# A change to a kernel

A Trainium2 kernel in raw Bass. Each change is traced through the code before it is run; then its result is given, and at the end why.

## The inputs

From the reference program:

~~~python
kernel_name = 'mk_adaln_d1_jaxref_r8_2e1a45'
~~~

The reference program's inputs, by name, type and shape:

~~~text
L0_attn_hidden_states: float32 [1, 1024, 512]
L0_attn_w_qkv: float32 [512, 6144]
L0_attn_w_o: float32 [4096, 512]
L0_ffn_gate_qweight: int32 [64, 1376]
L0_ffn_gate_scales: float16 [4, 1376]
L0_ffn_gate_zeros: int32 [4, 172]
L0_ffn_up_qweight: int32 [64, 1376]
L0_ffn_up_scales: float16 [4, 1376]
L0_ffn_up_zeros: int32 [4, 172]
L0_ffn_down_qweight: int32 [172, 512]
L0_ffn_down_scales: float16 [11, 512]
L0_ffn_down_zeros: int32 [11, 64]
L0_c: float32 [1, 512]
L0_wmod: float32 [512, 3072]
~~~

## The kernel

This version passes the check below. Parts that the changes do not touch are left out, as marked.

~~~python
import numpy as np
import concourse.bass as bass
from concourse import mybir
F32 = mybir.dt.float32
F32R = mybir.dt.float32r
F16 = mybir.dt.float16
I32 = mybir.dt.int32
ALU = mybir.AluOpType
ACT = mybir.ActivationFunctionType
P = 128
S = 1024
H = 512
NH, NKV, D = 32, 8, 128
G = NH // NKV
NT = S // P
KT = H // P
HALF = 512
INTER = 1376
PACK = 8
NC_FULL, C_LAST = INTER // P, INTER % P
NCH = NC_FULL + 1
ROWS = P // PACK
MASKED = 1.0e30
EPS = 1e-5
PAIRS = NKV // 2
UNITS = 2 * NT
BLOCKS = NT * (NT + 1)
A, B = 0, 1
GATE_BANK = 3
MOD_BANK = 6
T_BANK, O_BANK, M_BANK = 4, 6, 7
USES = ([("q", A, g) for g in range(G - 1)] + [("k", A, 0), ("v", A, 0), ("v", B, 0), ("q", A, G - 1)]
        + [("q", A, g) for g in range(G)] + [("q", B, g) for g in range(G)] + [("k", B, 0)]
        + [("q", B, g) for g in range(G)])
NU = len(USES)
RING = 4
LAG = 2
NORM_PARTS = [[slice(0, 4), slice(4, 8)], [slice(0, 8)]]
NORM_PARTS_BEFORE = [0, 2]
FINB = 4
XNB = 4
LNF = 4
PT = 3
USE_QA1, USE_QB0, USE_KB, USE_QB1 = 7, 11, 15, 16
HEAD_GROUPS = ([("q", A, g, 0) for g in range(G - 1)]
               + [("k", A, 0, 0), ("v", A, 0, 0), ("v", A, 1, 0), ("q", A, G - 1, 0), ("v", A, 2, 0), ("v", A, 3, 0),
                  ("k", A, 0, 1)] + [("v", A, t, 0) for t in range(4, NT)])
HEAD_USES = [USES.index((kind, A, 0 if kind == "v" else n)) for kind, _hd, n, _half in HEAD_GROUPS]
HEAD_BANKS = (4, 5, 6)
SCORES_AFTER = [5, 7, 8, 9]
FILL = {}
for _i in range(G):
    FILL[(A, _i)] = [(int(_i == 0), ("q", A, _i, 1), USE_QA1 + _i)]
    FILL[(A, G + _i)] = [(0, ("q", B, _i, 0), USE_QB0 + _i)]
    FILL[(B, _i)] = [(int(_i == 0), ("q", B, _i, 1), USE_QB1 + _i)]
FILL[(A, NT - 1)] += [(2, ("k", B, 0, 0), USE_KB), (4, ("k", B, 0, 1), USE_KB)]
WO_AFTER = [9, 10, 11, 12]
WO_SLOTS = {(B, 0, 2): [0, 1], (B, 1, 0): [2], (B, 1, 1): [3]}
GROUPS = HEAD_GROUPS + [f[1] for hd in range(2) for i in range(NT) for f in FILL.get((hd, i), [])]
NG = len(GROUPS)
LAST_GROUP = []
for _u, (_k, _hd, _g) in enumerate(USES):
    _of = [n for n, (k, hd, m, half) in enumerate(GROUPS)
           if k == _k and (k == "v" or hd == _hd) and (k != "q" or m == _g)]
    if _k == "q":
        _of = [_of[0 if _u < USE_QA1 or _u in range(USE_QB0, USE_KB) else 1]]
    LAST_GROUP.append(max(_of))
def group_index(kind, hd, n, half):
    return GROUPS.index((kind, hd, n, half))
def block_index(hd, i, s):
    return hd * (BLOCKS // 2) + i * (i + 1) // 2 + s
def score_slots(hd, i):
    if hd == A and i == NT - 1:
        return [5, 6, 7, 7]
    return {0: [0, 0, 0, 0], 1: [0, 0, 1, 2], 4: [0, 1, 3, 4], 5: [0, 1, 3, 4], 6: [0, 2, 3, 5]}.get(i, [0, 1, 2, 3])
def wo_slot(hd, i):
    return i + 1
def slots(i):
    return range(i + 1 + LAG)
def uses_of(unit):
    return sorted({f[2] for f in FILL.get(unit, [])}) if unit else []
def next_unit(hd, i):
    if i + 1 < NT:
        return hd, i + 1
    return (B, 0) if hd == A else None
def group_bank(n):
    return HEAD_BANKS[n % len(HEAD_BANKS)] if n < len(HEAD_GROUPS) else M_BANK
def product_bank(n):
    return M_BANK if n < UNITS - 1 else 0
def score_width(i):
    return (i + 1) * P if i < 4 else (i + 1) * P // 2
def build(nc, x_in, w_qkv, w_o, qw, sc, zr, c_in, w_mod, sqrt_dist, head_table, ident_in, shift_in, out):
    at = [((nc.sbuf_base if not callable(nc.sbuf_base) else nc.sbuf_base()) + 63) // 64 * 64]
    def place(name, shape, dtype, offset=None):
        size = int(np.prod(shape[1:])) * mybir.dt.size(dtype)
        where = at[0] if offset is None else offset
        if offset is None:
            at[0] += (size + 31) // 32 * 32
        return nc.alloc_sbuf_tensor_at(name, shape, dtype, offset=where)
    x = place("x", [P, NT, H], F32)
    h_hi = place("h_hi", [P, KT, S], F32R)
# ... lines 102 to 144 left out
    wmod = place("wmod", [P, 3, KT, H], F32)
# ... lines 146 to 149 left out
    silu_b = place("silu_b", [P, KT, P], F32)
# ... lines 151 to 153 left out
    wmod2 = place("wmod2", [P, 3, KT, H], F32, base)
# ... lines 155 to 159 left out
    ln_f2 = place("ln_f2", [P, LNF, HALF], F32, ln_f2_at)
    xn2 = place("xn2", [P, XNB, H], F32, ln_f2_at - XNB * H * 4)
# ... lines 162 to 191 left out
    ps = nc.alloc_psum_tensor("ps", [P, 8, 512], F32)
    def r32(ap):
        return ap.bitcast(F32)
    sem = lambda name: nc.alloc_semaphore(name)
# ... lines 196 to 199 left out
    mod_loaded = [sem(f"mod_loaded{m}") for m in range(6)]
# ... lines 201 to 216 left out
    ln_f_done = sem("ln_f_done")
# ... lines 218 to 228 left out
    proj_done = sem("proj_done")
    proj_hi = sem("proj_hi")
    proj_split = sem("proj_split")
    s_done = sem("s_done")
# ... lines 233 to 243 left out
    y_done = sem("y_done")
    x_added = sem("x_added")
# ... lines 246 to 265 left out
    def alone(eng):
        eng.sem_inc(waits_passed, 1)
    def o_parts(n):
        return (o_hi, o_lo) if n < UNITS - 1 else (last_o_hi, last_o_lo)
    def d_parts(c):
        return (d_hi[:, c % 2, :], d_lo[:, c % 2, :]) if c < NCH - 1 else (last_d_hi, last_d_lo)
    W3 = w_qkv.rearrange("(k p) n -> p k n", p=P)
    def use_columns(u, it):
        kind, hd, g = USES[u]
        if kind == "q":
            return it * (2 * G * D) + (hd * G + g) * D
        return it * (2 * D) + (NH * D + (NKV * D if kind == "v" else 0) + hd * D)
    def h_lo_done(n, k):
        if n == 0:
            return h_lo_dve, k + 1
        return (h_lo_pool, k // 2 + 1) if k % 2 else (h_lo_dve, 2 * KT + k // 2 + 1)
    LN_BANK = lambda half, f: half * KT + f
    block = nc.Block()
    with block:
        @block.sync
        def _(sp):
            for t in range(NT):
                sp.dma_start(x[:, t, :], x_in[t * P:(t + 1) * P, :]).then_inc(x_in_sem[t], 16)
            wm = w_mod.rearrange("(k p) (m n) -> p m k n", p=P, m=6)
            sp.dma_start(table[:, :, :, :, :], head_table).then_inc(consts_loaded, 16)
            sp.dma_start(sdist[:, :], sqrt_dist).then_inc(consts_loaded, 16)
            with sp.Fori(0, PAIRS) as it:
                def load_wo(hd):
                    sp.wait_ge(wo_ready, (it * 2 + hd) * G + 1)
                    alone(sp)
                    rows = bass.ds(it * (2 * G * D) + hd * G * D, G * D)
                    sp.dma_start(wo_raw[:, :, :], w_o[rows, :].rearrange("(g p) n -> p g n", p=P)
                                 ).then_inc(wo_loaded, 16)
                for u in range(NU):
                    slot = u % RING
                    sp.wait_ge(w_ready, it * NU + (u + 1))
                    alone(sp)
                    sp.dma_start(w_raw[:, slot, :, :], W3[:, :, bass.ds(use_columns(u, it), P)]
                                 ).then_inc(w_loaded[slot], 16)
                    if u == 2:
                        load_wo(A)
                    if u == USE_QA1 + G:
                        load_wo(B)
            sp.wait_ge(s_done, PAIRS * UNITS * G)
            for j, m in enumerate((4, 3, 5)):
                sp.dma_start(wmod2[:, j, :, :], wm[:, m, :, :]).then_inc(mod_loaded[m], 16)
            sp.wait_ge(proj_done, PAIRS * NG + 1)
            sp.wait_ge(wo_ready, PAIRS * 2 * G + 1)
            sp.dma_start(shifts[:, :], shift_in).then_inc(shifts_loaded, 16)
            def load_gu(c, par, width, count):
                sp.wait_ge(wf_ready, count)
                alone(sp)
                for m in range(2):
                    cols = bass.ds(c * P, width)
                    for k in range(KT):
                        src = qw[m][k * ROWS:(k + 1) * ROWS, cols]
                        sp.dma_start(q4[:, par, m, k, 0:width],
# ... lines 323 to 334 left out
            def load_down(c):
                par, rows = c % 2, (ROWS if c < NC_FULL else C_LAST // PACK)
                sp.dma_start(qd[0:rows * PACK, par, :],
                             qw[2][c * ROWS:c * ROWS + rows, :].unsqueeze(1).to_broadcast([rows, PACK, H])
                             ).then_inc(d_loaded[par], 16)
                sp.dma_start(sd[:, par, :], sc[2][c:c + 1, :].to_broadcast([P, H])
                             ).then_inc(d_loaded[par], 16)
                sp.dma_start(zd[:, par, :], zr[2][c:c + 1, :].to_broadcast([P, H // PACK])
                             ).then_inc(d_loaded[par], 16)
            sp.wait_ge(x_added, PAIRS * UNITS + 1)
            for c in range(NCH):
                if c >= 2:
# ... lines 347 to 354 left out
        def _(pool):
            pool.sem_inc(w_ready, RING)
            def layer_norm(n, ln_f, half):
                for k in range(half * KT + 1, (half + 1) * KT, 2):
                    tok, f = slice(k // KT * HALF, (k // KT + 1) * HALF), k % KT
                    pool.wait_ge(h_hi_done, n * 2 * KT + k + 1)
                    pool.tensor_tensor(h_lo[:, f, tok], ln_f[:, k % LNF, :], r32(h_hi[:, f, tok]),
                                       ALU.subtract).then_inc(h_lo_pool, 1)
            with pool.Fori(0, PAIRS) as it:
                def scale_wo(hd, g):
                    pool.wait_ge(wo_loaded, it * 32 + (hd + 1) * 16)
                    pool.tensor_tensor(wo_raw[:, g, :], wo_raw[:, g, :], gate_a[:, :], ALU.mult
                                       ).then_inc(wo_scaled, 1)
                def split_use(u):
                    slot = u % RING
                    pool.wait_ge(w_loaded[slot], it * (NU // RING * 16) + (u // RING + 1) * 16)
                    pool.wait_ge(proj_done, it * NG + (LAST_GROUP[u - RING] + 2 if u >= RING else 1))
                    alone(pool)
                    pool.tensor_scalar(w_hi[:, slot, :, :], w_raw[:, slot, :, :], 1.0, 1.0, ALU.mult, ALU.mult
                                       ).then_inc(w_hi_done, 1)
                    pool.wait_ge(w_hi_done, it * NU + (u + 1))
                    pool.tensor_tensor(w_lo[:, slot, :, :], w_raw[:, slot, :, :], r32(w_hi[:, slot, :, :]),
                                       ALU.subtract).then_inc(w_ready, 1)
                def normalise(hd, i, g):
                    pool.wait_ge(inv_ready, it * (UNITS * G) + ((hd * NT + i) * G + g + 1))
                    alone(pool)
                    rows = probs[:, i % 2, g, 0:(i + 1) * P]
                    pool.tensor_scalar(rows, rows, inv[:, i % 2, g:g + 1], 1.0, ALU.mult, ALU.mult
                                       ).then_inc(normed, 1)
# ... lines 384 to 402 left out
            def lo_weights(n, m, par, width):
                pool.wait_ge(wf_hi, n + 1)
                pool.tensor_tensor(gu_lo[:, par, m, :, 0:width],
                                   wf[:, m, 0:KT * width].rearrange("p (k n) -> p k n", k=KT),
                                   r32(gu_hi[:, par, m, :, 0:width]), ALU.subtract).then_inc(wf_split, 1)
            def lo_activation(n, c, half, width):
                pool.wait_ge(act_hi, n + 1)
                tok = slice(half * HALF, (half + 1) * HALF)
                pool.tensor_tensor(t_lo[0:width, c, tok], act2[0:width, half, :], r32(t_hi[0:width, c, tok]),
                                   ALU.subtract).then_inc(act_split, 1)
# ... lines 413 to 415 left out
            def ffn_chunk(c, par, width, following):
                if following:
                    for m in range(2):
                        lo_weights((c + 1) * 2 + m, m, 1 - par, following)
                else:
                    lo_down(0)
                for half in range(2):
                    lo_activation(c * 2 + half, c, half, width)
            def lo_down(c):
                n = P if c < NC_FULL else C_LAST
                pool.wait_ge(wf_hi, 2 * NCH + c + 1)
                hi, lo = d_parts(c)
                pool.tensor_tensor(lo[0:n, :], wf[0:n, c % 2, :], r32(hi[0:n, :]), ALU.subtract
                                   ).then_inc(wf_split, 1)
# ... lines 430 to 435 left out
        def _(act):
# ... lines 437 to 439 left out
            for j, m in enumerate((1, 0)):
                act.dma_start(wmod[:, j, :, :], wm[:, m, :, :]).then_inc(mod_loaded[m], 16)
            act.wait_ge(c_loaded, 16)
            nc.scalar.activation(c_tmp[:, 0, :], c_col[:, :], ACT.Exp, scale=-1.0).then_inc(silu_exp, 1)
            def move_row(n, rows):
                act.wait_ge(mod_row_done, n + 1)
                nc.scalar.activation(rows[0:1, n % 2, :], ps[0:1, 4 + n % 2, :], ACT.Copy).then_inc(mod_row_moved, 1)
            def square_root(part, tiles):
                act.wait_ge(var_ready, part + 1)
                nc.scalar.activation(std[:, tiles], moments[:, tiles, 1], ACT.Sqrt, bias=eps_col[:, 0:1]
                                     ).then_inc(std_ready, 1)
            def layer_norm(n, scale_col, bias_col, ln_f, between=(None, None)):
                for k in range(2 * KT):
                    half, f = k // KT, k % KT
                    if f == 0 and between[half]:
                        between[half]()
                    if k == 0:
                        act.wait_ge(cols_ready, n + 1)
                    act.wait_ge(xn_moved, n * NT + (half + 1) * (NT // 2))
                    if k >= LNF:
                        act.wait_ge(*h_lo_done(n, k - LNF))
                    nc.scalar.activation(ln_f[:, k % LNF, :], ps[:, LN_BANK(half, f), :], ACT.Identity,
                                         scale=mod_cols[:, scale_col, f:f + 1],
                                         bias=mod_cols[:, bias_col, f:f + 1]).then_inc(ln_f_done, 1)
            move_row(0, mod_rows)
            square_root(0, NORM_PARTS[0][0])
            act.wait_ge(x_in_sem[NT - 1], 16)
            act.dma_start(wmod[:, 2, :, :], wm[:, 2, :, :]).then_inc(mod_loaded[2], 16)
            move_row(1, mod_rows)
            square_root(1, NORM_PARTS[0][1])
            layer_norm(0, 0, 1, ln_f)
            with act.Fori(0, PAIRS) as it:
                def project_hi(kind, hd, n, half):
                    G_i = group_index(kind, hd, n, half)
                    act.wait_ge(proj_done, it * NG + (G_i + 2))
                    bank = ps[:, group_bank(G_i), :]
                    tok = slice(half * HALF, (half + 1) * HALF)
                    if kind == "q":
                        ins = nc.scalar.activation(q_hi[:, n, tok], bank, ACT.Copy,
                                                   scale=consts[:, 0, hd, n:n + 1])
                    elif kind == "k":
                        ins = nc.scalar.activation(k_hi[:, tok], bank, ACT.Copy)
                    else:
                        ins = nc.scalar.activation(v_hi[:, :, n, :],
                                                   bank[:, 0:2 * D].rearrange("p (a d) -> p a d", a=2), ACT.Copy)
                    ins.then_inc(proj_hi, 1)
                def exponential(hd, i, g):
                    n = (hd * NT + i) * G + g
                    act.wait_ge(shift_ready, it * (UNITS * G) + (n + 1))
                    rows = probs[:, i % 2, g, 0:(i + 1) * P]
                    nc.scalar.activation(rows, rows, ACT.Exp, scale=consts[:, 2, hd, g:g + 1],
                                         bias=shift[:, i % 2, g:g + 1],
                                         accum_out=rowsum[:, i % 2, g:g + 1]).then_inc(exp_done, 1)
                def split_wo_hi(hd, g):
                    act.wait_ge(y_done, it * UNITS + (hd * NT + 1))
                    act.wait_ge(wo_scaled, it * (2 * G) + (hd * G + g + 1))
                    nc.scalar.activation(wo_hi[:, g, :], wo_raw[:, g, :], ACT.Copy).then_inc(wo_hi_done, 1)
                act.wait_ge(head_consts, it + 1)
                for j, grp in enumerate(HEAD_GROUPS):
                    project_hi(*grp)
                    if j - 1 in SCORES_AFTER:
                        exponential(A, 0, SCORES_AFTER.index(j - 1))
                    if j in WO_AFTER:
                        split_wo_hi(A, WO_AFTER.index(j))
                for hd in range(2):
                    for i in range(NT):
                        nxt = next_unit(hd, i)
                        waiting = []
                        for s in slots(i):
                            if s <= i:
                                b = block_index(hd, i, s)
                                act.wait_ge(t_done, it * BLOCKS + (b + 2))
                                act.wait_ge(pv_done, it * BLOCKS + (b + 1))
                                nc.scalar.activation(pt_hi[:, b % PT, :], ps[:, T_BANK + b % 2, :], ACT.Copy
                                                     ).then_inc(pt_hi_done, 1)
                            for g in waiting:
                                exponential(*nxt, g)
                            waiting = [g for g in range(G) if nxt and score_slots(hd, i)[g] == s]
                            for slot, grp, _u in FILL.get((hd, i), []):
                                if slot == s:
                                    project_hi(*grp)
                            for g in WO_SLOTS.get((hd, i, s), []):
                                split_wo_hi(hd, g)
                        for g in waiting:
                            exponential(*nxt, g)
                        n = hd * NT + i
                        act.wait_ge(pv_done, it * BLOCKS + (block_index(hd, i, i) + 1 + PT))
                        if n < UNITS - 1:
                            act.wait_ge(y_done, it * UNITS + (n + 1))
                        nc.scalar.activation(o_parts(n)[0][:, :], ps[:, O_BANK, :], ACT.Copy
                                             ).then_inc(o_hi_done, 1)
            def hi_weights(n, m, par, width):
                act.wait_ge(wf_ready, n + 5)
                if n >= 4:
                    act.wait_ge(up_done, n // 2 * 2 - 2)
                nc.scalar.activation(gu_hi[:, par, m, :, 0:width],
                                     wf[:, m, 0:KT * width].rearrange("p (k n) -> p k n", k=KT), ACT.Copy
                                     ).then_inc(wf_hi, 1)
            def ffn_chunk(c, par, width, following):
                for half in range(2):
                    n = c * 2 + half
                    act.wait_ge(gate_done, n + 1)
                    if n >= 1:
                        act.wait_ge(silu_done, n)
                    nc.scalar.activation(sig[0:width, :], ps[0:width, 2 * (n % 4), :], ACT.Sigmoid
                                         ).then_inc(sig_done, 1)
                    if half == 0 and following:
                        for m in range(2):
                            hi_weights((c + 1) * 2 + m, m, 1 - par, following)
                    elif half == 0:
                        hi_down(0)
                    act.wait_ge(act_ready, n + 1)
                    nc.scalar.activation(t_hi[0:width, c, half * HALF:(half + 1) * HALF],
                                         act2[0:width, half, :], ACT.Copy).then_inc(act_hi, 1)
            def hi_down(c):
                n = P if c < NC_FULL else C_LAST
                act.wait_ge(wf_ready, 4 + 2 * NCH + c + 1)
                if 2 <= c < NCH - 1:
                    act.wait_ge(d_used, c - 1)
                nc.scalar.activation(d_parts(c)[0][0:n, :], wf[0:n, c % 2, :], ACT.Copy).then_inc(wf_hi, 1)
            move_row(2, mod_rows2)
            square_root(2, NORM_PARTS[1][0])
            move_row(3, mod_rows2)
            layer_norm(1, 2, 3, ln_f2, (lambda: hi_weights(0, 0, 0, P), lambda: hi_weights(1, 1, 0, P)))
            for c in range(NC_FULL):
                ffn_chunk(c, c % 2, P, P if c + 1 < NC_FULL else C_LAST)
            ffn_chunk(NC_FULL, 0, C_LAST, 0)
            for c in range(1, NCH):
                hi_down(c)
            for t in range(NT):
                act.wait_ge(y2_done, t + 1)
                if t >= 2:
                    act.wait_ge(fin_step, t - 1)
                nc.scalar.activation(o16[:, t % 2, :], ps[:, t, :], ACT.Copy).then_inc(o16_done, 1)
        @block.vector
        def _(dve):
# ... lines 576 to 579 left out
            dve.sem_inc(o_split, 1)
            dve.sem_inc(x_added, 1)
            dve.sem_inc(wf_ready, 4)
            dve.memset(eps_col[:, :], EPS).then_inc(silu_step, 1)
# ... lines 584 to 589 left out
            dve.wait_ge(silu_step, 4)
            dve.tensor_copy(silu_b[:, :, :], silu_c[:, :].unsqueeze(2).to_broadcast([P, KT, P])
                            ).then_inc(silu_ready, 1)
            def statistics(t):
                dve.bn_stats(stats[:, t, :], x[:, t, :]).then_inc(stat_step, 1)
            def aggregate(tiles, count):
                dve.wait_ge(stat_step, count)
                for t in range(tiles.start, tiles.stop):
                    dve.bn_aggr(moments[:, t, :], stats[:, t, :]).then_inc(stat_step, 1)
                count += tiles.stop - tiles.start
                dve.wait_ge(stat_step, count)
                dve.sem_inc(var_ready, 1)
                return count
            def clamp(gate, size, value, count):
                dve.scalar_tensor_tensor(out=size, in0=value, scalar=-1.0, in1=value, op0=ALU.mult, op1=ALU.max
                                         ).then_inc(gate_step, 1)
                dve.wait_ge(gate_step, count + 1)
                dve.tensor_scalar(size, size, 0.25, None, ALU.max).then_inc(gate_step, 1)
                dve.tensor_scalar(value, value, 0.0, 2.0, ALU.is_ge, ALU.mult).then_inc(gate_step, 1)
                dve.wait_ge(gate_step, count + 3)
                dve.scalar_tensor_tensor(out=gate, in0=value, scalar=-1.0, in1=size, op0=ALU.add,
                                         op1=ALU.mult).then_inc(gate_step, 1)
            def normalise_rows(n, half, xn):
                for t in range(half * 4, half * 4 + 4):
                    if t >= XNB:
                        dve.wait_ge(xn_moved, n * NT + t - XNB + 1)
                    dve.tensor_scalar(xn[:, t % XNB, :], x[:, t, :], moments[:, t, 0:1], rstd[:, t:t + 1],
                                      ALU.subtract, ALU.mult).then_inc(xn_ready, 1)
            def split_rows(n, half, ln_f):
                tok = slice(half * HALF, (half + 1) * HALF)
                for f in range(KT):
                    k = half * KT + f
                    dve.wait_ge(ln_f_done, n * 2 * KT + k + 1)
                    dve.tensor_copy(h_hi[:, f, tok], ln_f[:, k % LNF, :]).then_inc(h_hi_done, 1)
                    if n == 0 or k % 2 == 0:
                        dve.wait_ge(h_hi_done, n * 2 * KT + k + 1)
                        dve.tensor_tensor(h_lo[:, f, tok], ln_f[:, k % LNF, :], r32(h_hi[:, f, tok]),
                                          ALU.subtract).then_inc(h_lo_dve, 1)
            def inverse_std(tiles, part, count):
                dve.wait_ge(std_ready, part + 1)
                dve.reciprocal(rstd[:, tiles], std[:, tiles]).then_inc(stat_step, 1)
                dve.wait_ge(stat_step, count + 1)
                return count + 1
            count = 0
# ... lines 634 to 650 left out
            dve.wait_ge(mod_done, 2)
            dve.tensor_copy(g_tmp[:, 0, :], ps[:, GATE_BANK, :]).then_inc(gate_row, 1)
            dve.wait_ge(gate_row, 1)
            clamp(gate_a[:, :], g_tmp[:, 1, :], g_tmp[:, 0, :], 2)
# ... lines 655 to 657 left out
            with dve.Fori(0, PAIRS) as it:
                def project_lo(kind, hd, n, half):
                    G_i = group_index(kind, hd, n, half)
                    dve.wait_ge(proj_hi, it * NG + (G_i + 1))
                    bank = ps[:, group_bank(G_i), :]
                    tok = slice(half * HALF, (half + 1) * HALF)
                    if kind == "q":
                        ins = dve.scalar_tensor_tensor(out=q_lo[:, n, tok], in0=bank,
                                                       scalar=consts[:, 0, hd, n:n + 1],
                                                       in1=r32(q_hi[:, n, tok]), op0=ALU.mult, op1=ALU.subtract)
                    elif kind == "k":
                        ins = dve.tensor_tensor(k_lo[:, tok], bank, r32(k_hi[:, tok]), ALU.subtract)
                    else:
                        ins = dve.tensor_tensor(v_lo[:, :, n, :],
                                                bank[:, 0:2 * D].rearrange("p (a d) -> p a d", a=2),
                                                r32(v_hi[:, :, n, :]), ALU.subtract)
                    ins.then_inc(proj_split, 1)
                def bias_and_minimum(hd, i, g, blocks_before):
                    n = (hd * NT + i) * G + g
                    dve.wait_ge(s_done, it * (UNITS * G) + (n + 1))
                    dve.wait_ge(t_done, it * BLOCKS + (blocks_before + 1))
                    alone(dve)
                    w, wb = (i + 1) * P, score_width(i)
                    nb, bank = w // wb, 2 * (g % 2)
                    dve.tensor_tensor_reduce(
                        out=probs[:, i % 2, g, 0:w].rearrange("p (b n) -> p b n", b=nb),
                        in0=ps[:, bank:bank + nb, 0:wb],
                        in1=sdist[:, S - w:S].rearrange("p (b n) -> p b n", b=nb),
                        scale=1.0, scalar=3.0e38, op0=ALU.add, op1=ALU.min,
                        accum_out=low[:, i % 2, g:g + 1]).then_inc(s_biased, 1)
                    dve.wait_ge(s_biased, it * (UNITS * G) + (n + 3))
                    dve.tensor_tensor(shift[:, i % 2, g:g + 1], low[:, i % 2, g:g + 1],
                                      consts[:, 1, hd, g:g + 1], ALU.mult).then_inc(shift_ready, 1)
                def invert(hd, i, g):
                    dve.wait_ge(exp_done, it * (UNITS * G) + ((hd * NT + i) * G + g + 1))
                    dve.reciprocal(inv[:, i % 2, g:g + 1], rowsum[:, i % 2, g:g + 1]).then_inc(inv_ready, 1)
                def add_product(n):
                    i = n % NT
                    if n > NT:
                        dve.wait_ge(x_added, it * UNITS + (n + 1))
                        statistics(i - 1)
                    dve.wait_ge(y_done, it * UNITS + (n + 2))
                    dve.tensor_tensor(x[:, i, :], ps[:, product_bank(n), :], x[:, i, :], ALU.add
                                      ).then_inc(x_added, 1)
                dve.tensor_copy(consts[:, :, :, :], table[:, bass.ds(it, 1), :, :, :].rearrange(
                    "p a c h g -> p (a c) h g")).then_inc(head_consts, 1)
                dve.wait_ge(head_consts, it + 1)
                def split_wo_lo(hd, g):
                    dve.wait_ge(wo_hi_done, it * (2 * G) + (hd * G + g + 1))
                    dve.tensor_tensor(wo_lo[:, g, :], wo_raw[:, g, :], r32(wo_hi[:, g, :]), ALU.subtract
                                      ).then_inc(wo_ready, 1)
                for j, grp in enumerate(HEAD_GROUPS):
                    project_lo(*grp)
                    if j in WO_AFTER:
                        split_wo_lo(A, WO_AFTER.index(j))
                    if j in SCORES_AFTER:
                        bias_and_minimum(A, 0, SCORES_AFTER.index(j), 0)
                    if j - 2 in SCORES_AFTER:
                        invert(A, 0, SCORES_AFTER.index(j - 2))
                for hd in range(2):
                    for i in range(NT):
                        nxt = next_unit(hd, i)
                        waiting, exps = [], []
                        for s in slots(i):
                            if s <= i:
                                b = block_index(hd, i, s)
                                dve.wait_ge(pt_hi_done, it * BLOCKS + (b + 1))
                                dve.tensor_tensor(pt_lo[:, b % PT, :], ps[:, T_BANK + b % 2, :],
                                                  r32(pt_hi[:, b % PT, :]), ALU.subtract).then_inc(pt_split, 1)
                            if nxt:
                                fresh = [g for g in range(G) if score_slots(hd, i)[g] == s]
                                for g in fresh:
                                    bias_and_minimum(*nxt, g, block_index(hd, i, 0))
                                for g in waiting:
                                    invert(*nxt, g)
                                waiting = fresh
                            for slot, grp, _u in FILL.get((hd, i), []):
                                if slot == s:
                                    project_lo(*grp)
                            if s == wo_slot(hd, i) and 0 < hd * NT + i < UNITS - 1:
                                add_product(hd * NT + i - 1)
                            for g in WO_SLOTS.get((hd, i, s), []):
                                split_wo_lo(hd, g)
                        for g in waiting:
                            invert(*nxt, g)
                        n = hd * NT + i
                        dve.wait_ge(o_hi_done, it * UNITS + (n + 1))
                        hi, lo = o_parts(n)
                        dve.tensor_tensor(lo[:, :], ps[:, O_BANK, :], r32(hi[:, :]), ALU.subtract
                                          ).then_inc(o_split, 1)
                add_product(UNITS - 2)
                add_product(UNITS - 1)
            def dequantise(n, q, z, s, w, groups, rows, loaded, count, buffer_free):
                width = q.shape[-1]
                k = n_dq[0]
                n_dq[0] += 1
                dve.wait_ge(loaded, count)
                size = groups * width
                nv = nib[0:rows, 0:size].rearrange("p (k n) -> p k n", k=groups)
# ... lines 757 to 775 left out
                                         scalar=-1.0, in1=s, op0=ALU.add, op1=ALU.mult).then_inc(wf_ready, 1)
            n_dq = [0]
            def dequantise_gu(c, par, width, which=(0, 1)):
                for m in which:
                    n = 2 * c + m
                    dequantise(n, q4[:, par, m, :, 0:width], z4[:, par, m, :, 0:width // PACK],
                               s4[:, par, m, :, 0:width], wf[:, m, :], KT, P, gu_loaded[par],
                               (c // 2 + 1) * 16 * 2 * (KT + 2),
                               (lambda: dve.wait_ge(wf_split, n - 1)) if n >= 2 else None)
            dve.wait_ge(x_added, PAIRS * UNITS + 1)
            statistics(NT - 1)
            count = aggregate(slice(0, NT), count + PAIRS * (NT - 1) + 1)
            inverse_std(slice(0, NT), 2, count)
            normalise_rows(1, 0, xn2)
            dve.tensor_copy(silu_b2[:, :, :], silu_c[:, :].unsqueeze(2).to_broadcast([P, KT, P])
                            ).then_inc(silu_ready, 1)
            dve.wait_ge(shifts_loaded, 16)
            dequantise_gu(0, 0, P, (0,))
            dve.wait_ge(mod_done, 3)
            dve.tensor_scalar(mod_cols[:, 2, :], ps[:, MOD_BANK, 0:KT], 1.0, None, ALU.add).then_inc(gate_step, 1)
            dve.tensor_copy(mod_cols[:, 3, :], ps[:, MOD_BANK, KT:2 * KT]).then_inc(gate_step, 1)
            dve.wait_ge(gate_step, 8)
            dve.sem_inc(cols_ready, 1)
            dequantise_gu(0, 0, P, (1,))
            split_rows(1, 0, ln_f2)
            dve.wait_ge(mod_done, 4)
            dve.tensor_copy(gate_b[:, :], ps[:, M_BANK, :]).then_inc(gate_row, 1)
            normalise_rows(1, 1, xn2)
            split_rows(1, 1, ln_f2)
            def ffn_chunk(c, par, width, following):
                for half in range(2):
                    n = c * 2 + half
                    dve.wait_ge(sig_done, n + 1)
                    if n >= 1:
                        dve.wait_ge(act_ready, n)
                    dve.tensor_tensor(act1[0:width, :], ps[0:width, 2 * (n % 4), :], sig[0:width, :], ALU.mult
                                      ).then_inc(silu_done, 1)
                    dve.wait_ge(silu_done, n + 1)
                    dve.wait_ge(up_done, n + 1)
                    if n >= 2:
                        dve.wait_ge(act_split, n - 1)
                    dve.tensor_tensor(act2[0:width, half, :], ps[0:width, 2 * (n % 4) + 1, :],
                                      act1[0:width, :], ALU.mult).then_inc(act_ready, 1)
            def dequantise_down(c):
                n = P if c < NC_FULL else C_LAST
                dequantise(2 * NCH + c, qd[0:n, c % 2, :].unsqueeze(1), zd[0:n, c % 2, :].unsqueeze(1),
                           sd[0:n, c % 2, :].unsqueeze(1), wf[:, c % 2, :], 1, n, d_loaded[c % 2],
                           (c // 2 + 1) * 48, lambda: dve.wait_ge(wf_split, 2 * NCH + c - 1))
# ... lines 824 to 841 left out
        def _(pe):
# ... lines 843 to 846 left out
            def products(out_ap, terms, done=None):
                for n, (l_hi, l_lo, r_hi, r_lo) in enumerate(terms):
                    pe.matmul(out_ap, l_hi, r_hi, start=(n == 0), stop=False)
                    pe.matmul(out_ap, l_hi, r_lo, start=False, stop=False)
                    ins = pe.matmul(out_ap, l_lo, r_hi, start=False, stop=(n == len(terms) - 1))
                return ins
            def modulation_columns(w, which, rows, rows_before):
                for j, m in enumerate(which):
                    pe.wait_ge(mod_loaded[m], 16)
                    for k in range(KT):
                        ins = pe.matmul(ps[0:1, 4 + j, :], silu_c[:, k:k + 1], w[:, j, k, :],
# ... lines 858 to 864 left out
                ins.then_inc(mod_done, 1)
            def modulation_rows(w, m, bank, silu_b):
                pe.wait_ge(mod_loaded[m], 16)
                for k in range(KT):
                    ins = pe.matmul(ps[:, bank, :], silu_b[:, k, :], w[:, 2, k, :],
                                    start=(k == 0), stop=(k == KT - 1))
                ins.then_inc(mod_done, 1)
            def transpose_rows(n, half, xn):
                for t in range(half * 4, half * 4 + 4):
                    pe.wait_ge(xn_ready, n * NT + t + 1)
                    for f in range(KT):
                        c = (t % 4) * P
                        ins = pe.transpose(ps[:, LN_BANK(half, f), c:c + P], xn[:, t % XNB, f * P:(f + 1) * P],
                                           ident[:, :])
                    ins.then_inc(xn_moved, 1)
            def wait_h(n, half):
                for k in (half * KT + KT - 2, half * KT + KT - 1):
                    pe.wait_ge(*h_lo_done(n, k))
            pe.wait_ge(silu_ready, 1)
            pe.wait_ge(ident_loaded, 16)
            modulation_columns(wmod, (1, 0), mod_rows, 0)
            transpose_rows(0, 0, xn)
            pe.wait_ge(cols_ready, 1)
            transpose_rows(0, 1, xn)
            wait_h(0, 0)
            modulation_rows(wmod, 2, GATE_BANK, silu_b)
            with pe.Fori(0, PAIRS) as it:
                def project(kind, hd, n, half, use):
                    G_i = group_index(kind, hd, n, half)
                    in_head = G_i < len(HEAD_GROUPS)
                    if G_i < 3:
                        pe.wait_ge(ln_f_done, group_bank(G_i) + 1)
                    if in_head and G_i < 2:
                        pe.wait_ge(pt_split, it * BLOCKS + 2)
                    elif in_head and G_i < 3:
                        pe.wait_ge(o_split, it * UNITS + 1)
                    elif in_head:
                        pe.wait_ge(proj_split, it * NG + (G_i - 3 + 2))
                    else:
                        pe.wait_ge(proj_split, it * NG + (G_i + 1))
                    bank = ps[:, group_bank(G_i), :]
                    tok = slice(half * HALF, (half + 1) * HALF)
                    slot = use % RING
                    if kind == "v":
                        pe.wait_ge(w_ready, it * NU + (use + 2 + RING))
                        tt = slice(n * P, (n + 1) * P)
                        ins = products(bank[:, 0:2 * D],
                                       [(h_hi[:, k, tt], h_lo[:, k, tt], w_hi[:, slot:slot + 2, k, :],
                                         w_lo[:, slot:slot + 2, k, :]) for k in range(KT)])
                    else:
                        pe.wait_ge(w_ready, it * NU + (use + 1 + RING))
                        ins = products(bank, [(w_hi[:, slot, k, :], w_lo[:, slot, k, :], h_hi[:, k, tok],
                                               h_lo[:, k, tok]) for k in range(KT)])
                    ins.then_inc(proj_done, 1)
                def score(hd, i, g):
                    n = (hd * NT + i) * G + g
                    half = i // 4
                    need = max(group_index("q", hd, g, half), group_index("k", hd, 0, half))
                    pe.wait_ge(proj_split, it * NG + (need + 2))
                    pe.wait_ge(s_biased, it * (UNITS * G) + (n + 1))
                    lo = slice(i * P, (i + 1) * P)
                    wb = score_width(i)
                    for b in range((i + 1) * P // wb):
                        keys = slice(b * wb, b * wb + max(wb, 256))
                        ins = products(ps[:, 2 * (g % 2) + b, 0:max(wb, 256)],
                                       [(q_hi[:, g, lo], q_lo[:, g, lo], k_hi[:, keys], k_lo[:, keys])])
                    ins.then_inc(s_done, 1)
                def transpose_block(hd, i, s):
                    b = block_index(hd, i, s)
                    pe.wait_ge(pt_split, it * BLOCKS + (b + 1))
                    if b < 2:
                        pe.wait_ge(proj_split, it * NG + (len(HEAD_GROUPS) + b))
                    for g in range(G):
                        if s == 0:
                            pe.wait_ge(normed, it * (UNITS * G) + ((hd * NT + i) * G + g + 1))
                        ins = pe.transpose(ps[:, T_BANK + b % 2, g * P:(g + 1) * P],
                                           probs[:, i % 2, g, s * P:(s + 1) * P], ident[:, :])
                    ins.then_inc(t_done, 1)
                def attend(hd, i, s):
# ... lines 944 to 952 left out
                    ins.then_inc(pv_done, 1)
                    return ins
                def output_product(n, groups_before):
                    pe.wait_ge(o_split, it * UNITS + (n + 2))
                    pe.wait_ge(wo_ready, it * (2 * G) + ((n // NT + 1) * G + 1))
                    if n < UNITS - 1:
                        pe.wait_ge(x_added, it * UNITS + (n + 1))
                        pe.wait_ge(proj_split, it * NG + (groups_before + 1))
                    cols = [slice(g * P, (g + 1) * P) for g in range(G)]
                    hi, lo = o_parts(n)
                    products(ps[:, product_bank(n), :], [(hi[:, cols[g]], lo[:, cols[g]], wo_hi[:, g, :],
                                                          wo_lo[:, g, :]) for g in range(G)]).then_inc(y_done, 1)
                done = len(HEAD_GROUPS)
                for j, grp in enumerate(HEAD_GROUPS):
                    if grp == ("k", A, 0, 1):
                        wait_h(0, 1)
                    project(*grp, HEAD_USES[j])
                    if j in SCORES_AFTER:
                        score(A, 0, SCORES_AFTER.index(j))
                for hd in range(2):
                    for i in range(NT):
                        n = hd * NT + i
                        nxt = next_unit(hd, i)
                        for s in slots(i):
                            if s <= i:
                                transpose_block(hd, i, s)
                            if nxt:
                                for g in range(G):
                                    if score_slots(hd, i)[g] == s:
                                        score(*nxt, g)
                            for slot, grp, use in FILL.get((hd, i), []):
                                if slot == s:
                                    pe.wait_ge(x_added, it * UNITS + max(n, 1))
                                    project(*grp, use)
                                    done += 1
                            if s == wo_slot(hd, i) and 0 < n < UNITS - 1:
                                output_product(n - 1, done)
                            if s >= LAG:
                                attend(hd, i, s - LAG)
                output_product(UNITS - 2, done)
                output_product(UNITS - 1, done)
            pe.wait_ge(pt_split, PAIRS * BLOCKS + 2)
            pe.wait_ge(o_split, PAIRS * UNITS + 1)
            modulation_columns(wmod2, (4, 3), mod_rows2, 2)
            transpose_rows(1, 0, xn2)
            pe.wait_ge(silu_ready, 2)
            modulation_rows(wmod2, 5, M_BANK, silu_b2)
            pe.wait_ge(cols_ready, 2)
            pe.wait_ge(gate_row, 2)
            transpose_rows(1, 1, xn2)
            for c in range(NCH):
                width, par = (P if c < NC_FULL else C_LAST), c % 2
                for half in range(2):
                    n = 2 * c + half
                    tok = slice(half * HALF, (half + 1) * HALF)
                    if c == 0:
                        wait_h(1, half)
# ... lines 1010 to 1016 left out
            def down(c, t):
                rows = P if c < NC_FULL else C_LAST
                tok = slice(t * P, (t + 1) * P)
                l1, l2, (r1, r2) = t_hi[0:rows, c, tok], t_lo[0:rows, c, tok], (d[0:rows, :] for d in d_parts(c))
                pe.matmul(ps[:, t, :], l1, r1, start=(c == 0), stop=False)
                pe.matmul(ps[:, t, :], l1, r2, start=False, stop=False)
                return pe.matmul(ps[:, t, :], l2, r1, start=False, stop=(c == NCH - 1))
            pe.wait_ge(act_ready, 2 * NCH - 2)
            for c in range(NCH - 2):
# ... lines 1026 to 1036 left out
def kernel(**inputs):
# ... lines 1038 to 1043 left out
    def dram(name, a):
        a = _np.ascontiguousarray(a)
        arrays[name] = a
        return nc.dram_tensor(name, a.shape, _mybir.dt.from_np(a.dtype), kind="ExternalInput").ap()
# ... lines 1048 to 1058 left out
    args = [
# ... lines 1060 to 1071 left out
        nc.dram_tensor("out_dram", (S, H), F32, kind="ExternalOutput").ap(),
# ... lines 1073 to 1077 left out
~~~

## The check

Each version is built for the chip and then run in the instruction-level simulator with its race detector on. The run must end, and the outputs must be finite and agree with the reference within bounds. A version can fail by a data race, a semaphore race, a deadlock, NaN or inf, wrong values, a read of memory that it has not written, or a refusal by the build. The simulator fills memory that was never written with NaN and refuses most reads of bytes that still belong to an earlier tile. The race detector takes semaphore waits and drains, with what follows from them, as order. Queue order serves between TensorE's matmuls and transposes, except in the row-tile case below; on another engine it does not order a compute instruction's write after an earlier compute instruction's read, whatever the distance. It also counts as data races, when nothing orders them, two engines on one PSUM bank and 32-partition quadrant, reads included; two matmuls from different row tiles of one tiling mode into one bank and quadrant; and two Pool instructions in which different Q7 cores both read or both write the same 16 partitions, the cores being counted from each operand's start partition. A wait on an engine's compute instruction covers its earlier compute instructions. Most reads of SBUF or PSUM bytes last written under another tensor's name are refused, padding included.

## Change 1, to the kernel above

~~~diff
--- before.py
+++ after.py
@@ -26,7 +26,7 @@
 UNITS = 2 * NT
 BLOCKS = NT * (NT + 1)
 A, B = 0, 1
-GATE_BANK = 3
+GATE_BANK = 0
 MOD_BANK = 6
 T_BANK, O_BANK, M_BANK = 4, 6, 7
 USES = ([("q", A, g) for g in range(G - 1)] + [("k", A, 0), ("v", A, 0), ("v", B, 0), ("q", A, G - 1)]
@@ -48,14 +48,16 @@
 HEAD_USES = [USES.index((kind, A, 0 if kind == "v" else n)) for kind, _hd, n, _half in HEAD_GROUPS]
 HEAD_BANKS = (4, 5, 6)
 SCORES_AFTER = [5, 7, 8, 9]
+FIRST_SLOT = 2
+KB_SLOTS = (3, 5)
 FILL = {}
 for _i in range(G):
-    FILL[(A, _i)] = [(int(_i == 0), ("q", A, _i, 1), USE_QA1 + _i)]
+    FILL[(A, _i)] = [(FIRST_SLOT if _i == 0 else 0, ("q", A, _i, 1), USE_QA1 + _i)]
     FILL[(A, G + _i)] = [(0, ("q", B, _i, 0), USE_QB0 + _i)]
-    FILL[(B, _i)] = [(int(_i == 0), ("q", B, _i, 1), USE_QB1 + _i)]
-FILL[(A, NT - 1)] += [(2, ("k", B, 0, 0), USE_KB), (4, ("k", B, 0, 1), USE_KB)]
-WO_AFTER = [9, 10, 11, 12]
-WO_SLOTS = {(B, 0, 2): [0, 1], (B, 1, 0): [2], (B, 1, 1): [3]}
+    FILL[(B, _i)] = [(FIRST_SLOT if _i == 0 else 0, ("q", B, _i, 1), USE_QB1 + _i)]
+FILL[(A, NT - 1)] += [(KB_SLOTS[0], ("k", B, 0, 0), USE_KB), (KB_SLOTS[1], ("k", B, 0, 1), USE_KB)]
+WO_AFTER = {9: [0, 1], 10: [2], 11: [3]}
+WO_SLOTS = {(B, 0, 1): [0, 1], (B, 1, 0): [2, 3]}
 GROUPS = HEAD_GROUPS + [f[1] for hd in range(2) for i in range(NT) for f in FILL.get((hd, i), [])]
 NG = len(GROUPS)
 LAST_GROUP = []
@@ -72,9 +74,9 @@
 def score_slots(hd, i):
     if hd == A and i == NT - 1:
         return [5, 6, 7, 7]
-    return {0: [0, 0, 0, 0], 1: [0, 0, 1, 2], 4: [0, 1, 3, 4], 5: [0, 1, 3, 4], 6: [0, 2, 3, 5]}.get(i, [0, 1, 2, 3])
+    return {0: [0, 0, 1, 1], 1: [0, 0, 1, 2], 4: [0, 1, 3, 4], 5: [0, 1, 3, 4], 6: [0, 2, 3, 5]}.get(i, [0, 1, 2, 3])
 def wo_slot(hd, i):
-    return i + 1
+    return i + 1 if i > 0 else 0
 def slots(i):
     return range(i + 1 + LAG)
 def uses_of(unit):
@@ -307,7 +309,7 @@
                     if u == USE_QA1 + G:
                         load_wo(B)
             sp.wait_ge(s_done, PAIRS * UNITS * G)
-            for j, m in enumerate((4, 3, 5)):
+            for j, m in enumerate((4, 3)):
                 sp.dma_start(wmod2[:, j, :, :], wm[:, m, :, :]).then_inc(mod_loaded[m], 16)
             sp.wait_ge(proj_done, PAIRS * NG + 1)
             sp.wait_ge(wo_ready, PAIRS * 2 * G + 1)
@@ -499,8 +501,8 @@
                     project_hi(*grp)
                     if j - 1 in SCORES_AFTER:
                         exponential(A, 0, SCORES_AFTER.index(j - 1))
-                    if j in WO_AFTER:
-                        split_wo_hi(A, WO_AFTER.index(j))
+                    for g in WO_AFTER.get(j, []):
+                        split_wo_hi(A, g)
                 for hd in range(2):
                     for i in range(NT):
                         nxt = next_unit(hd, i)
@@ -515,11 +517,11 @@
                             for g in waiting:
                                 exponential(*nxt, g)
                             waiting = [g for g in range(G) if nxt and score_slots(hd, i)[g] == s]
+                            for g in WO_SLOTS.get((hd, i, s), []):
+                                split_wo_hi(hd, g)
                             for slot, grp, _u in FILL.get((hd, i), []):
                                 if slot == s:
                                     project_hi(*grp)
-                            for g in WO_SLOTS.get((hd, i, s), []):
-                                split_wo_hi(hd, g)
                         for g in waiting:
                             exponential(*nxt, g)
                         n = hd * NT + i
@@ -557,8 +559,10 @@
                 if 2 <= c < NCH - 1:
                     act.wait_ge(d_used, c - 1)
                 nc.scalar.activation(d_parts(c)[0][0:n, :], wf[0:n, c % 2, :], ACT.Copy).then_inc(wf_hi, 1)
+            act.wait_ge(s_done, PAIRS * UNITS * G)
+            act.dma_start(wmod2[:, 2, :, :], wm[:, 5, :, :]).then_inc(mod_loaded[5], 16)
+            square_root(2, NORM_PARTS[1][0])
             move_row(2, mod_rows2)
-            square_root(2, NORM_PARTS[1][0])
             move_row(3, mod_rows2)
             layer_norm(1, 2, 3, ln_f2, (lambda: hi_weights(0, 0, 0, P), lambda: hi_weights(1, 1, 0, P)))
             for c in range(NC_FULL):
@@ -708,8 +712,8 @@
                                       ).then_inc(wo_ready, 1)
                 for j, grp in enumerate(HEAD_GROUPS):
                     project_lo(*grp)
-                    if j in WO_AFTER:
-                        split_wo_lo(A, WO_AFTER.index(j))
+                    for g in WO_AFTER.get(j, []):
+                        split_wo_lo(A, g)
                     if j in SCORES_AFTER:
                         bias_and_minimum(A, 0, SCORES_AFTER.index(j), 0)
                     if j - 2 in SCORES_AFTER:
@@ -719,25 +723,31 @@
                         nxt = next_unit(hd, i)
                         waiting, exps = [], []
                         for s in slots(i):
+                            fresh = [g for g in range(G) if nxt and score_slots(hd, i)[g] == s]
+                            if i == 0:
+                                for g in fresh:
+                                    bias_and_minimum(*nxt, g, block_index(hd, i, 0))
                             if s <= i:
                                 b = block_index(hd, i, s)
                                 dve.wait_ge(pt_hi_done, it * BLOCKS + (b + 1))
                                 dve.tensor_tensor(pt_lo[:, b % PT, :], ps[:, T_BANK + b % 2, :],
                                                   r32(pt_hi[:, b % PT, :]), ALU.subtract).then_inc(pt_split, 1)
                             if nxt:
-                                fresh = [g for g in range(G) if score_slots(hd, i)[g] == s]
-                                for g in fresh:
-                                    bias_and_minimum(*nxt, g, block_index(hd, i, 0))
+                                if i > 0:
+                                    for g in fresh:
+                                        bias_and_minimum(*nxt, g, block_index(hd, i, 0))
                                 for g in waiting:
                                     invert(*nxt, g)
                                 waiting = fresh
+                            if i == 0 and s == wo_slot(hd, i) and hd == B:
+                                add_product(NT - 1)
+                            for g in WO_SLOTS.get((hd, i, s), []):
+                                split_wo_lo(hd, g)
                             for slot, grp, _u in FILL.get((hd, i), []):
                                 if slot == s:
                                     project_lo(*grp)
-                            if s == wo_slot(hd, i) and 0 < hd * NT + i < UNITS - 1:
+                            if i > 0 and s == wo_slot(hd, i) and hd * NT + i < UNITS - 1:
                                 add_product(hd * NT + i - 1)
-                            for g in WO_SLOTS.get((hd, i, s), []):
-                                split_wo_lo(hd, g)
                         for g in waiting:
                             invert(*nxt, g)
                         n = hd * NT + i
@@ -785,22 +795,22 @@
             dve.wait_ge(x_added, PAIRS * UNITS + 1)
             statistics(NT - 1)
             count = aggregate(slice(0, NT), count + PAIRS * (NT - 1) + 1)
-            inverse_std(slice(0, NT), 2, count)
-            normalise_rows(1, 0, xn2)
             dve.tensor_copy(silu_b2[:, :, :], silu_c[:, :].unsqueeze(2).to_broadcast([P, KT, P])
                             ).then_inc(silu_ready, 1)
             dve.wait_ge(shifts_loaded, 16)
             dequantise_gu(0, 0, P, (0,))
+            inverse_std(slice(0, NT), 2, count)
+            normalise_rows(1, 0, xn2)
             dve.wait_ge(mod_done, 3)
             dve.tensor_scalar(mod_cols[:, 2, :], ps[:, MOD_BANK, 0:KT], 1.0, None, ALU.add).then_inc(gate_step, 1)
             dve.tensor_copy(mod_cols[:, 3, :], ps[:, MOD_BANK, KT:2 * KT]).then_inc(gate_step, 1)
             dve.wait_ge(gate_step, 8)
             dve.sem_inc(cols_ready, 1)
             dequantise_gu(0, 0, P, (1,))
-            split_rows(1, 0, ln_f2)
+            normalise_rows(1, 1, xn2)
             dve.wait_ge(mod_done, 4)
             dve.tensor_copy(gate_b[:, :], ps[:, M_BANK, :]).then_inc(gate_row, 1)
-            normalise_rows(1, 1, xn2)
+            split_rows(1, 0, ln_f2)
             split_rows(1, 1, ln_f2)
             def ffn_chunk(c, par, width, following):
                 for half in range(2):
@@ -886,8 +896,9 @@
             transpose_rows(0, 0, xn)
             pe.wait_ge(cols_ready, 1)
             transpose_rows(0, 1, xn)
+            pe.wait_ge(ln_f_done, 1)
+            modulation_rows(wmod, 2, GATE_BANK, silu_b)
             wait_h(0, 0)
-            modulation_rows(wmod, 2, GATE_BANK, silu_b)
             with pe.Fori(0, PAIRS) as it:
                 def project(kind, hd, n, half, use):
                     G_i = group_index(kind, hd, n, half)
@@ -982,7 +993,8 @@
                                         score(*nxt, g)
                             for slot, grp, use in FILL.get((hd, i), []):
                                 if slot == s:
-                                    pe.wait_ge(x_added, it * UNITS + max(n, 1))
+                                    products_before = n if slot > wo_slot(hd, i) and n > 0 else max(n - 1, 0)
+                                    pe.wait_ge(x_added, it * UNITS + products_before + 1)
                                     project(*grp, use)
                                     done += 1
                             if s == wo_slot(hd, i) and 0 < n < UNITS - 1:
~~~

### Trace

1. Inventory, in diff order.
 - `GATE_BANK` 3→0.
 - `FIRST_SLOT = 2`, `KB_SLOTS = (3, 5)`: slots of fill projections in bank 7. `WO_AFTER` and `WO_SLOTS` regrouped: `wo_hi`, `wo_lo`.
 - `score_slots(0)` becomes [0,0,1,1]; `wo_slot(0)` becomes 0.
 - SP keeps m=4,3 of `wmod2`; ACT issues m=5 after an `s_done` wait.
 - ACT: head and unit `wo` splits reordered; `square_root(2)` before `move_row(2)`.
 - DVE: `wo` loop; for i=0, `bias_and_minimum` before `pt_lo`; `add_product(7)` at (B,0) slot 0; `wo` before `project_lo`.
 - DVE tail: `silu_b2` and dequantise before `inverse_std`; `normalise_rows(1,1)` before the gate copy.
 - PE: gate rows after `ln_f_done` 1, before `wait_h(0,0)`; new `x_added` count for fills.

2. Does the gate matmul in bank 0 overwrite transposed rows still needed? `LN_BANK(0,0)`=0 is read only by ACT at k=0, whose completion makes `ln_f_done` 1. PE has `pe.wait_ge(ln_f_done, 1)` ahead of `modulation_rows`. ACT reads banks 1 to 7 afterwards. ACT issues the m=2 DMA before `layer_norm(0…)`, so `mod_loaded[2]` needs nothing from this wait.

3. Who orders the first score, which writes bank 0, after DVE's gate copy? `score(A,0,0)` has need = max(0,3)=3, so it waits `proj_split` 5. The count starts at 1 (a project waits G_i+1 for its predecessor), so 5 is DVE's split of group 3, after the gate copy in DVE's program. A wait on that instruction covers earlier DVE ones. The bank-0 WAR is ordered.

4. Group numbering: the head has 14 groups, the fills 8+2+4, NG=28. Only slots change, and (A,7) keeps order 0,3,5. `slots(0)` is 0..2, so slot 2 exists; (A,7) has 0..9.

5. K of B: `score(B,0,0)` at (A,7) slot 5 needs k B half 0, projected at slot 3. Its keys are 0:256, in half 0. The B write to `k_hi` waits for its `proj_done`, after the last A score (issued in (A,6)) on PE. DVE does bias at slot 5 and then splits half 1, in PE's order.

6. Unit (A,0), score ring: g0,g1 at slot 0, g2,g3 at slot 1. g2 waits `s_biased` n+1 with initial 2, i.e. g0's reduction. DVE now does it before `pt_lo`; it waits `s_done` and `t_done` blocks_before+1. For (A,0) that is the prior pair's last block (initial 1); for (B,0) it is 37, i.e. block 35 of (A,7), the earlier user of the same probs parity. PE's slot-0 transpose waits `normed` from inverts finished earlier and `pt_split` two blocks back, not this `pt_lo`. No cycle.

7. Slot 1 and 2 of (A,0): ACT does exp g0,g1, then at slot 2 exp g2,g3, then `project_hi`. DVE inverts g0,g1 at slot 1, g2,g3 at slot 2, then `project_lo`. PE issues the fill at slot 2 before `attend`. The fill needs `proj_split` 15, all head splits. A Pool that normalised all four before splitting use 7 would still find g3 scored at slot 1, ahead of the fill.

8. Product 7 at (B,0) slot 0, n=8. PE waits `o_split` 9 (unit 7, DVE's end of (A,7)), `wo_ready` 5, `x_added` 8 (product 6, added at (A,7) slot 8), `proj_split` 24+1. DVE's `add_product(7)` waits `y_done` 9 after its biases g0,g1, which PE scored before the product. Counts match.

9. Fill waits: (B,0) slot 2 > `wo_slot` 0 gives products_before 8, `x_added` 9, exactly product 7 added, so bank 7 is free. (A,7): n=7, slots ≤8, count 7, products 0..5 issued. (A,0): 1. (B,1): n=9, slot 0, count 9, product 8 issued at slot 2. All agree. `add_product` runs on DVE for (A,1..7),(B,0..6), the same set as on PE.

10. Overwrite of `wo_hi` by B's split: at (B,0,1) it waits `y_done` 9, product 7, issued at PE slot 0. Splits 2,3 sit at (B,1,0); product 8 at (B,1) slot 2 waits `wo_ready` 9. Every split also waits `wo_scaled`.

11. Could Pool's order of `scale_wo` against `normalise` now close a cycle? DVE at j=9 needs wo 0 and 1 before `invert` of g1; earlier only wo 0 came there. At (B,0,1) splits 0,1 precede the inverts of g2,g3. A Pool that scaled B after normalising all of (B,1) would hang. Those Pool lines are left out, so this remains an open risk; a Pool that scales all four together before them is fine.

12. `wmod2[:, 2]` from ACT: same threshold 256 on `s_done` as SP's, after ACT's own loop. The last score follows PE's waits on `w_ready`, `proj_split` and `wo_ready`, so earlier writers of reused space are as ordered as before. PE waits `mod_loaded[5]` 16, still one DMA.

13. Does moving `inverse_std` remove cover for `silu_b2`, `wf` or `nib` writes over ACT-touched bytes? DVE has already waited for final `y_done`; PE's last product waited `o_split`, which followed ACT's last `o_hi`. All ACT loop work is covered. dequantise is partly left out, with the overlays; `gate_step` 8 and `stat_step` count+1 keep their printed totals.

14. Tail deadlock test: ACT `square_root(2)` needs `var_ready` 3, sent by DVE before any modulation wait. DVE then dequantises (SP's visible waits concern loop ends, `wf_ready` and `x_added`) and normalises rows 0..3. PE transposes, giving `xn_moved` 12 and `mod_done` 4. `normalise_rows(1,1)` needs `xn_moved` 9..12, available without `gate_row`. `gate_row` 2 then releases PE's second half. ACT k=0..3 has no `h_lo` wait; `hi_weights(1…)` needs `wf_ready` 6, produced before; k=4 needs `split_rows(1,0)`, after the gate copy and independent of ACT's k=4. It closes.

15. Bank 7 in the tail: gate rows are read by the `gate_b` copy, and `transpose_rows(1,1)` waits `gate_row` 2. Bank 6 is read before `cols_ready` 2. Ordered.

16. Forecast: no printed line yields a fault. The riskiest new access is bank 0 holding the gate, closed by `pe.wait_ge(ln_f_done, 1)` in front and `proj_split` behind. The remaining doubt is a hang through Pool's unseen scaling order. A pass is expected.

Verdict before the run: it passes the check (chance of passing: 83 in 100).

### Result

The version passed the check.

## Why change 1 passed

A near version failed with a data race:

~~~text
PsumBankConflict: PSUM bank conflict (core 0): DVE READ(ps) and the earlier PE WRITE(ps) both use PSUM bank 7, partitions 0-31, and nothing orders them: the earlier instruction is PE instruction #872 and engine DVE is only synchronized with PE instructions through #854.
Prior Instruction I-5747 :  PE Matmult out=[dt.float32@ps_set+3584:[[4096, 128], [1, 512]]] in=[dt.float32r@h_hi_50_set+3584:[[4096, 128], [1, 512]], dt.float32r@w_lo_75_set+384:[[2048, 128], [1, 128]]] start_tensor_calc=False stop_tensor_calc=True tile_size=(128, 128) tile_position=(0, 0)  update:S[proj_done]++1
[cut]
~~~

From that version to this one:

~~~diff
--- before.py
+++ after.py
@@ -994,5 +994,6 @@
                             for slot, grp, use in FILL.get((hd, i), []):
                                 if slot == s:
-                                    pe.wait_ge(x_added, it * UNITS + max(n, 1))
+                                    products_before = n if slot > wo_slot(hd, i) and n > 0 else max(n - 1, 0)
+                                    pe.wait_ge(x_added, it * UNITS + products_before + 1)
                                     project(*grp, use)
                                     done += 1
~~~

The easiest place to break is bank 7 at unit (B,0). The change moves `output_product(7)` to slot 0, ahead of the fill `("q", B, 0, 1)` at `FIRST_SLOT = 2`. Both use `M_BANK`, so the fill must wait until DVE's `add_product(NT - 1)` has read product 7.

`x_added` starts at 1. At n=8, slot 2 > `wo_slot` 0, so `products_before` is 8 and PE waits for 9, exactly products 0..7 added. The near version's `max(n, 1)` waited for 8, which covers products 0..6 only. For every other fill the two formulas agree: 1 at (A,0), n elsewhere.

The message fits. `ps_set+3584` is bank 7. `w_lo` at 384 is ring slot 0, k=3. `h_hi` at 3584 is k=3, second half. In bank 7 that fits use 16, the (B,0) fill, and also use 8 at (A,1); only for use 16 does the repair change the wait. The DVE read is likely `add_product(7)`; the message does not name its operands.

In the kernel before the change, the fill stood at slot 1 ahead of product 7 in the same slot, and the product waited on `proj_split`, so `max(n, 1)` was enough.

The deciding rule is in the check and the Trainium skill's PSUM page: two engines on one bank and quadrant must be ordered. The count comes from the code.

On a chip. No chip run of this version is shown, and a pass in the simulator leaves that open.

The trace in hindsight. Step 9 decided it: "`x_added` 9, exactly product 7 added, so bank 7 is free" names the line whose absence fails the near version. Its other counts, 7 at (A,7), 9 at (B,1) and 1 at (A,0), recount correctly.

Step 16 ranked the gate in bank 0 as the riskiest access, though the near run shows bank 7 to be at least as exposed. Step 11 left Pool's order of `scale_wo` and `normalise` open because those lines are not printed; the pass shows no hang there in the simulator. Steps 13 and 14 also leaned on partly unseen `dequantise` and overlay lines; the pass shows no race or deadlock from them there.

To carry over. When a product and a projection sharing a PSUM bank swap order within a unit, recount the projection's wait so that it covers the read-out of the product now issued before it, at each unit where the order changed.
